# A change to a kernel

A Trainium2 kernel in raw Bass. Each change is traced through the code before it is run; then its result is given, and at the end why.

## The inputs

The reference program's inputs, by name, type and shape:

~~~text
x: float32 [128, 32, 256]
itok_B_1_198: int32 [128]
itok_Bx257_0_4111: int32 [128, 257]
itok_B_37_3939: int32 [128]
L0_cond_weights: float32 [200, 32, 32]
L1_cond_Wq: float32 [256, 256]
L1_cond_Wk: float32 [128, 256]
L1_cond_Wv: float32 [128, 256]
L1_cond_Wo: float32 [256, 256]
L1_cond_q_norm_scale: float32 [32]
L1_cond_k_norm_scale: float32 [32]
L1_cond_k_blocks: float32 [4112, 4, 16, 32]
L1_cond_v_blocks: float32 [4112, 4, 16, 32]
~~~

## The kernel

This version passes the check below. Parts that the changes do not touch are left out, as marked.

~~~python
import numpy as np
import concourse.bass as bass
from concourse import mybir
from contextlib import ExitStack
F32 = mybir.dt.float32
I32 = mybir.dt.int32
ALU = mybir.AluOpType
ACT = mybir.ActivationFunctionType
AX = mybir.AxisListType
P = 128
B, T, D = 128, 32, 256
H, G, HD = 8, 4, 32
H2 = H // G
HALF = HD // 2
BLOCK, WINDOW = 16, 128
NBLK = 257
CACHE = 16 * NBLK
CONDS = 200
EPS = 1e-6
THETA = 10000.0
SCALE = 256.0 ** (-0.5)
BW = G * BLOCK * HD
TOK = G * HD
TPS = P // T
NT = B // TPS
NG = NT // 2
SLOTS = 11
PADDED = 16
BACK = WINDOW // BLOCK
WR = 3
KEYS = SLOTS * BLOCK
CH = KEYS // 2
NW = WR * B
SKIP = 65536.0
BIG = float(2.0 ** 100)
HUGE = 3.0e38
TWO_PI_A, TWO_PI_B = 6.28125, 0.0019350051879882812
TWO_PI_C = float(2 * np.pi - TWO_PI_A - TWO_PI_B)
ROUND = float(1.5 * 2 ** 23)
PI_IN = 3.1415925
def constants():
# ... lines 42 to 44 left out
    row = lambda a: np.tile(np.asarray(a, np.float64).reshape(1, -1), (P, 1))
# ... lines 46 to 70 left out
def build(nc, at, x, cond, table, kv_lens, l0_w, wq, wk, wv, wo, q_scale, k_scale, k_blocks, v_blocks, consts, out):
    with ExitStack() as ctx:
        def sb(name, cols, dt=F32):
            return ctx.enter_context(nc.sbuf_tensor(name, [P, cols], dt))
        def sem(name):
            return ctx.enter_context(nc.semaphore(name))
        l0_rows = nc.dram_tensor("l0_rows", (B, T * HD), F32, kind="Internal").ap()
        new_kv = nc.dram_tensor("new_kv", (B * T, 2 * TOK), F32, kind="Internal").ap()
        upd = [nc.dram_tensor(n, (NW, BW), F32, kind="Internal").ap() for n in ("updated_k", "updated_v")]
        X = sb("x_res", NT * D)
        Q = sb("q_rows", NT * D)
        CST = sb("consts", consts.shape[1])
        WO_T = sb("wo_t", H2 * D)
        RSTD_Q = sb("rstd_q", NT * H)
        small = sb("small", 520)
        ints = sb("ints", 120, I32)
        ARENA = sb("arena", 31744)
        def c(name, a=0, b=None):
            s, n = at[name]
            return CST[:, s + a:s + (n if b is None else b)]
# ... lines 91 to 101 left out
        qk_gain = cut(4 * HD)
        match, miss = cut(SLOTS), cut(SLOTS)
        ss, sd = cut(HD), cut(HD)
# ... lines 105 to 113 left out
        idx_cache, idx_upd = icut(NG), icut(NG)
        def region(s, n):
            return ARENA[:, s:s + n]
        BASE = [[region(4096 * j + 2048 * kv, BW) for kv in range(2)] for j in range(WR)]
        W_RAW = region(0, 1536).rearrange("p (o d) -> p o d", d=D)
        TBL_I = ARENA[:, 1536:1536 + NBLK].bitcast(I32)
        TBL = region(1536 + NBLK, NBLK)
        ANG = [region(2050 + 512 * i, NT * HALF) for i in range(3)]
        EQ = region(3586, WR * NW)
        JUNK = region(4738, NW)
        ROWS = region(5122, 512)
        CAND = region(5634, WR * BLOCK * B).rearrange("p (o j b) -> p o j b", j=WR, b=B)
        DIAG = region(11778, 512)
        MATCHES = region(5634, SLOTS * NW)
        LHS = [region(5634 + 4224 + P * i, P) for i in range(2)]
        R0 = 12288
        MERGE = [region(R0 + 4096 * j, BLOCK * 2 * TOK) for j in range(WR)]
        ROW = region(R0, NT * 2 * TOK).rearrange("p (j c) -> p j c", c=2 * TOK)
        A1 = R0 + 8192
        L0_W = region(A1, NT * HD).rearrange("p (j d) -> p j d", d=HD)
        W_DIAG = [region(A1 + 1024 + P * i, P) for i in range(2)]
        W_QKV = region(A1 + 1280, 2 * 512).rearrange("p (c n) -> p c n", c=2)
        X1S = [region(A1 + 2304 + D * i, D) for i in range(2)]
        X1T = [region(A1 + 2816 + D * i, D) for i in range(2)]
        SQ, TA, TB = (region(24576 + 1024 * i, 1024) for i in range(3))
        TABS = [region(27648 + 1024 * i, NT * HD).rearrange("p (j d) -> p j d", d=HD) for i in range(4)]
        COS_Q, SIN_Q, COS_K, SIN_K = TABS
        KG = [region(2048 * i, BW) for i in range(2)]
        VG = [region(4096 + 2048 * i, BW) for i in range(2)]
        KT = [region(8192 + 2048 * i, BW) for i in range(2)]
        VT = [region(12288 + 2048 * i, BW) for i in range(2)]
        PR = [region(16384 + H * KEYS * i, H * KEYS).rearrange("p (h k) -> p h k", k=KEYS) for i in range(2)]
        PT = [region(19200 + 2048 * i, 2048) for i in range(2)]
        VR = [region(23296 + 1024 * i, 1024) for i in range(2)]
        QD = [region(25344 + 1024 * i, 1024).rearrange("p (h n) -> p h n", n=P) for i in range(2)]
        AT = [region(27392 + D * i, D) for i in range(2)]
        RB = region(27904, D)
        Y = [region(28160 + D * i, D) for i in range(2)]
        R32 = [region(28672 + D * i, D) for i in range(2)]
        QS = [region(29184 + D * i, D) for i in range(2)]
        MASK = [region(29696 + KEYS * i, KEYS) for i in range(2)]
        LOWER = region(30048, KEYS)
        NMAX = [region(30224 + H * i, H) for i in range(2)]
        SUMS = [region(30240 + H * i, H) for i in range(2)]
        PS = [ctx.enter_context(nc.psum_tensor(f"bank{i}", [P, 512], F32)) for i in range(8)]
        S_BANK = ((0, 1, 2, 0), (1, 2, 0, 1))
        S_AGO = ((2, 2, 5, 3), (3, 3, 3, 3))
        O_PS, R_PS, Y_PS = PS[6][:, 0:D], PS[7][:, 0:D], PS[7][:, D:2 * D]
        consts_in, ints_in, w_in, gain_in, l0_got, l0_kept, l0_in = (sem(n) for n in (
            "consts_in", "ints_in", "w_in", "gain_in", "l0_got", "l0_kept", "l0_in"))
        x_in, cond_in = sem("x_in"), sem("cond_in")
        dve_step, pool_step, act_step = sem("dve_step"), sem("pool_step"), sem("act_step")
        spread_rhs, spread_ps, diag_set, rows_ps, rows_set = (sem(n) for n in (
            "spread_rhs", "spread_ps", "diag_set", "rows_ps", "rows_set"))
        cand_set, win_set, base_set, lhs_set, idx_ps, idx_set = (sem(n) for n in (
            "cand_set", "win_set", "base_set", "lhs_set", "idx_ps", "idx_set"))
        turned, kept_w, angles, sines, cosines, gains, tables = (sem(n) for n in (
            "turned", "kept_w", "angles", "sines", "cosines", "gains", "tables"))
        l0_w_set, w_diag_set, l0_done, x1_set, x1_turned, x1t_set, qkv_done, kv_kept = (sem(n) for n in (
            "l0_w_set", "w_diag_set", "l0_done", "x1_set", "x1_turned", "x1t_set", "qkv_done", "kv_kept"))
        k_squared, k_crossed, k_summed, k_root, k_roped, kv_stored = (sem(n) for n in (
            "k_squared", "k_crossed", "k_summed", "k_root", "k_roped", "kv_stored"))
        base_in = [sem(f"base_in{j}") for j in range(WR)]
        won_in = [sem(f"won_in{j}") for j in range(WR)]
        laid_k, laid_v, merged_k, merged_v, upd_stored = (sem(n) for n in (
            "laid_k", "laid_v", "merged_k", "merged_v", "upd_stored"))
        q_squared, q_summed, q_root, q_rstd = (sem(n) for n in ("q_squared", "q_summed", "q_root", "q_rstd"))
        cleared = sem("cleared")
        k_in = [sem(f"k_in{i}") for i in range(2)]
        v_in = [sem(f"v_in{i}") for i in range(2)]
        kt_set, vt_set, q_scaled, qd_set, mask_set = (sem(n) for n in (
            "kt_set", "vt_set", "q_scaled", "qd_set", "mask_set"))
# ... lines 186 to 190 left out
        KC, KN = 4, NT // 4
        QC, QN = 8, NT // 8
        block = ctx.enter_context(nc.Block())
# ... lines 194 to 232 left out
        def _(pool):
            steps = [0]
            def link(ins):
                steps[0] += 1
                ins.then_inc(pool_step, 1)
                pool.wait_ge(pool_step, steps[0])
# ... lines 239 to 245 left out
            pool.tensor_tensor(L0_W, L0_W, c("eye_t").unsqueeze(1).to_broadcast([P, NT, HD]), ALU.add).then_inc(l0_w_set, 1)
            pool.wait_ge(l0_w_set, 1)
            def w_diag(j, slot):
                pool.tensor_tensor(W_DIAG[slot].rearrange("p (s d) -> p s d", s=TPS),
                                   L0_W[:, bass.ds(j, 1), :].to_broadcast([P, TPS, HD]),
                                   c("same_quadrant").rearrange("p (s d) -> p s d", s=TPS),
                                   ALU.mult).then_inc(w_diag_set, 1)
            w_diag(0, 0)
            w_diag(1, 1)
            pool.wait_ge(rows_set, 1)
            per_off = [P, BLOCK, B]
            r_row = ROWS[:, NW:NW + B].unsqueeze(1).to_broadcast(per_off)
            off_col = c("off").unsqueeze(2).to_broadcast(per_off)
            token = c("first_token").unsqueeze(1).to_broadcast(per_off)
            link(pool.tensor_tensor(CAND[:, :, 2, :], off_col, r_row, ALU.subtract))
            link(pool.tensor_tensor(CAND[:, :, 1, :], CAND[:, :, 2, :], token, ALU.add))
            link(pool.tensor_scalar(CAND[:, :, 0, :], CAND[:, :, 2, :], 0.0, None, ALU.is_ge))
            link(pool.tensor_tensor(CAND[:, :, 0, :], CAND[:, :, 0, :], CAND[:, :, 1, :], ALU.mult))
            link(pool.tensor_scalar(CAND[:, :, 2, :], CAND[:, :, 2, :], 0.0, None, ALU.is_lt))
            link(pool.tensor_scalar(CAND[:, :, 1, :], CAND[:, :, 1, :], float(2 * BLOCK), None, ALU.add))
            link(pool.tensor_tensor(CAND[:, :, 2, :], CAND[:, :, 2, :], CAND[:, :, 1, :], ALU.mult))
            pool.tensor_scalar(CAND[:, :, 1, :], CAND[:, :, 1, :], float(BLOCK), None, ALU.subtract).then_inc(cand_set, 1)
            pool.wait_ge(cosines, 1)
            pool.wait_ge(gains, 1)
            sin, cos = (a.rearrange("p (j f) -> p j f", f=HALF) for a in (ANG[1], ANG[2]))
            for tabs, g0 in (((COS_K, SIN_K), 2 * HD), ((COS_Q, SIN_Q), 0)):
                gain = lambda a: qk_gain[:, g0 + a:g0 + a + HALF].unsqueeze(1).to_broadcast([P, NT, HALF])
                for tab, half, trig, g in ((0, 0, cos, 0), (0, 1, cos, HALF), (1, 0, sin, HD + HALF), (1, 1, sin, 0)):
                    pool.tensor_tensor(tabs[tab][:, :, HALF * half:HALF * (half + 1)], trig, gain(g),
                                       ALU.mult).then_inc(tables, 1)
            with pool.Fori(1, NG) as i:
                for u in range(2):
                    pool.wait_ge(l0_done, 2 * i + u - 1)
                    w_diag(2 * i + u, u)
            pool.wait_ge(tables, 8)
            with pool.Fori(0, KC) as n:
                tiles = bass.ds(KN * n, KN)
                k = ROW[:, tiles, 0:TOK]
                pool.wait_ge(kv_kept, KN * (n + 1))
                pool.tensor_tensor(SQ.rearrange("p (j c) -> p j c", c=TOK), k, k, ALU.mult).then_inc(k_squared, 1)
                for half in range(2):
                    for g in range(G):
                        src = ROW[:, tiles, HD * g + HALF * (1 - half):HD * g + HALF * (2 - half)]
                        dst = TB.rearrange("p (j c) -> p j c", c=TOK)[:, :, HD * g + HALF * half:HD * g + HALF * (half + 1)]
                        pool.tensor_tensor(dst, src, SIN_K[:, tiles, HALF * half:HALF * (half + 1)], ALU.mult).then_inc(k_crossed, 1)
                pool.wait_ge(k_roped, n + 1)
# ... lines 292 to 312 left out
            def gather(g):
                for buf, got, cache in ((KG, k_in, k_blocks), (VG, v_in, v_blocks)):
                    pool.indirect_dma_start(buf[g % 2], None, cache.rearrange("n g o d -> n (g o d)"),
                                            bass.IndirectOffsetOnAxis(idx_cache[:, g:g + 1], 0),
                                            bounds_check=CACHE - 1, oob_is_err=False).then_inc(got[g % 2], 16)
                for buf, got, new in ((KG, k_in, upd[0]), (VG, v_in, upd[1])):
                    pool.wait_ge(got[g % 2], 32 * (g // 2) + 16)
                    pool.indirect_dma_start(buf[g % 2], None, new,
                                            bass.IndirectOffsetOnAxis(idx_upd[:, g:g + 1], 0),
                                            bounds_check=NW - 1, oob_is_err=False).then_inc(got[g % 2], 16)
            gather(0)
            gather(1)
            pool.wait_ge(q_rstd, QC)
            for n in range(NT):
                if n >= 2:
# ... lines 328 to 332 left out
                if n % 2 == 1 and n // 2 + 2 < NG:
                    pool.wait_ge(kt_set, n + 1)
                    pool.wait_ge(vt_set, n + 1)
                    gather(n // 2 + 2)
        @block.vector
        def _(dve):
            steps = [0]
            def link(ins):
                steps[0] += 1
                ins.then_inc(dve_step, 1)
                dve.wait_ge(dve_step, steps[0])
# ... lines 344 to 353 left out
            link(dve.tensor_scalar(slot_no, c("slot"), a_f, -float(BACK), ALU.add, ALU.add))
# ... lines 355 to 362 left out
                dve.tensor_scalar(DIAG[:, B * j:B * (j + 1)], c("ident"), blk[:, BACK + j:BACK + j + 1], None,
                                  ALU.mult).then_inc(diag_set, 1)
            dve.tensor_scalar(DIAG[:, NW:NW + B], c("ident"), r_f, None, ALU.mult).then_inc(diag_set, 1)
# ... lines 366 to 388 left out
            link(dve.tensor_tensor(a2, a2, a2, ALU.mult))
            dve.tensor_scalar(a2, a2, -2.0, 1.0, ALU.mult, ALU.add).then_inc(cosines, 1)
            dve.wait_ge(rows_set, 1)
            for j in range(WR):
                dve.tensor_scalar(EQ[:, NW * j:NW * (j + 1)], ROWS[:, 0:NW], blk[:, BACK + j:BACK + j + 1], None,
                                  ALU.is_equal).then_inc(dve_step, 1)
            steps[0] += WR
            dve.wait_ge(dve_step, steps[0])
            dve.wait_ge(cand_set, 1)
            for j in range(WR):
# ... lines 399 to 421 left out
            dve.tensor_copy(idx_cache, PS[6][:, 0:NG]).then_inc(idx_set, 1)
            dve.tensor_copy(idx_upd, PS[6][:, NG:2 * NG]).then_inc(idx_set, 1)
            base = steps[0]
            per = 2
            dve.wait_ge(tables, 8)
            with dve.Fori(0, KC) as n:
                tiles = bass.ds(KN * n, KN)
                ta, tb = (a.rearrange("p (j c) -> p j c", c=TOK) for a in (TA, TB))
                dve.wait_ge(k_squared, n + 1)
                dve.tensor_reduce(ss, SQ.rearrange("p (h d) -> p h d", d=HD), AX.X, ALU.add).then_inc(k_summed, 1)
                for g in range(G):
                    dve.tensor_tensor(ta[:, :, HD * g:HD * (g + 1)], ROW[:, tiles, HD * g:HD * (g + 1)],
                                      COS_K[:, tiles, :], ALU.mult).then_inc(dve_step, 1)
                dve.wait_ge(k_crossed, 8 * n + 8)
                dve.wait_ge(dve_step, base + 6 * n + 4)
                dve.tensor_tensor(TA, TA, TB, ALU.add).then_inc(dve_step, 1)
                dve.wait_ge(k_root, n + 1)
                dve.reciprocal(sd, sd).then_inc(dve_step, 1)
                dve.wait_ge(dve_step, base + 6 * n + 6)
                dve.tensor_tensor(ROW[:, tiles, 0:TOK].rearrange("p j (g d) -> p j g d", d=HD),
                                  TA.rearrange("p (j g d) -> p j g d", g=G, d=HD),
                                  sd.rearrange("p (j g) -> p j g", g=G).unsqueeze(3).to_broadcast([P, KN, G, HD]),
                                  ALU.mult).then_inc(k_roped, 1)
            steps[0] = base + 6 * KC
            dve.wait_ge(kv_stored, 16 * KC)
            for j in range(WR):
                dve.wait_ge(base_in[j], 32)
                dve.tensor_copy(MERGE[j].rearrange("p (o c) -> p o c", o=BLOCK)[:, :, TOK:2 * TOK]
                                .rearrange("p o (g d) -> p g o d", g=G),
                                BASE[j][1].rearrange("p (g o d) -> p g o d", g=G, o=BLOCK)).then_inc(laid_v, 1)
            base = steps[0]
            with dve.Fori(0, QC) as n:
# ... lines 454 to 468 left out
                dve.reciprocal(RSTD_Q[:, bass.ds(QN * H * n, QN * H)], sd).then_inc(q_rstd, 1)
                dve.wait_ge(dve_step, base + 4 * n + 4)
            steps[0] = base + 4 * QC
            for j in range(WR):
# ... lines 473 to 479 left out
            def turn(buf, turned, got, done, g, p, half):
                dve.wait_ge(got[p], 16 * (g - p) + 32)
                cols = slice(BW // 2 * half, BW // 2 * (half + 1))
                dve.transpose(turned[p][:, cols].rearrange("p (g k o) -> p g o k", g=G // 2, o=BLOCK),
                              buf[p][:, cols].rearrange("p (g o d) -> p g o d", g=G // 2, d=HD)).then_inc(done, 1)
# ... lines 485 to 492 left out
            def mask_lower(n):
                dve.tensor_scalar(LOWER, c("neg_dist"), lo[:, bass.ds(n, 1)], 0.0, ALU.add, ALU.max).then_inc(mask_set, 1)
# ... lines 495 to 571 left out
        def _(act):
            for n in range(3):
                act.wait_ge(turned, n + 1)
                if n < 2:
                    act.activation(W_QKV[:, n, :], PS[n][:, :], ACT.Copy).then_inc(kept_w, 1)
                else:
                    act.activation(WO_T[:, :], PS[2][:, :], ACT.Copy).then_inc(kept_w, 1)
# ... lines 579 to 581 left out
            act.activation(ANG[1], ANG[0], ACT.Sin).then_inc(sines, 1)
            act.activation(ANG[2], ANG[0], ACT.Sin, scale=0.5).then_inc(sines, 1)
            def x1(j, slot):
                act.wait_ge(l0_done, j + 1)
                act.activation(X1S[slot], PS[slot][:, 0:D], ACT.Copy).then_inc(x1_set, 1)
                act.activation(X[:, bass.ds(D * j, D)], PS[slot][:, 0:D], ACT.Copy).then_inc(x1_set, 1)
            def turned_x1(j, slot):
                act.wait_ge(x1_turned, j + 1)
                act.activation(X1T[slot], PS[2 + slot][:, 0:D], ACT.Copy).then_inc(x1t_set, 1)
            def keep_qkv(j, slot):
                act.wait_ge(qkv_done, j + 1)
                act.activation(ROW[:, bass.ds(j, 1), :].rearrange("p o c -> p (o c)"), PS[4 + slot][:, D:2 * D], ACT.Copy).then_inc(kv_kept, 1)
                act.activation(Q[:, bass.ds(D * j, D)], PS[4 + slot][:, 0:D], ACT.Copy).then_inc(act_step, 1)
            def root(n, done, got):
                act.wait_ge(got, n + 1)
                act.activation(sd, ss, ACT.Sqrt, bias=c("eps"), scale=1.0 / HD).then_inc(done, 1)
            def chunk(k, last=False):
                for u in range(KN):
                    j, slot = KN * k + u, u % 2
                    turned_x1(j, slot)
                    if not (last and u == KN - 1):
                        x1(j + 1, 1 - slot)
                    keep_qkv(j, slot)
            act.wait_ge(l0_kept, 16)
            x1(0, 0)
            with act.Fori(0, KC - 1) as k:
                chunk(k)
            chunk(KC - 1, last=True)
            for n in range(KC):
                root(n, k_root, k_summed)
# ... lines 612 to 617 left out
            act.wait_ge(act_step, NT)
            def square_q(n):
                act.activation(SQ, Q[:, bass.ds(QN * D * n, QN * D)], ACT.Square).then_inc(q_squared, 1)
            square_q(0)
            with act.Fori(0, QC - 1) as n:
                root(n, q_root, q_summed)
                square_q(n + 1)
            root(QC - 1, q_root, q_summed)
# ... lines 626 to 645 left out
            def stage(n, m):
                b2, loop = m % 2, not isinstance(n, int)
                new, prev, old = loop or n < NT, loop or 1 <= n <= NT, loop or 2 <= n < NT + 2
                for g in range(G):
                    if new and g < 3:
                        exps(n, b2, g)
                    if old and g == 1:
                        keep_r(n - 2)
                    if prev and g in (1, 2):
                        keep_v(n - 1, 1 - b2, g - 1)
                    if prev:
                        keep_p(n - 1, 1 - b2, g)
                if new:
                    exps(n, b2, 3)
# ... lines 660 to 667 left out
        def _(pe):
# ... lines 669 to 684 left out
            def layer0(j, slot):
                pe.wait_ge(w_diag_set, j + 1)
                pe.matmul(PS[slot][:, 0:D], W_DIAG[slot], X[:, bass.ds(D * j, D)], start=True, stop=True).then_inc(l0_done, 1)
            def turn(j, slot):
                pe.wait_ge(x1_set, 2 * j + 2)
                for half in range(2):
                    ins = pe.transpose(PS[2 + slot][:, P * half:P * (half + 1)], X1S[slot][:, P * half:P * (half + 1)], ident)
                ins.then_inc(x1_turned, 1)
            def project(j, slot):
                pe.wait_ge(x1t_set, j + 1)
                for half in range(2):
                    ins = pe.matmul(PS[4 + slot][:, :], X1T[slot][:, P * half:P * (half + 1)], W_QKV[:, half, :],
                                    start=(half == 0), stop=(half == 1))
                ins.then_inc(qkv_done, 1)
            pe.wait_ge(x_in, 32)
            pe.wait_ge(kept_w, 3)
            layer0(0, 0)
            with pe.Fori(0, NG - 1) as i:
                for u in range(2):
                    turn(2 * i + u, u)
                    layer0(2 * i + u + 1, 1 - u)
                    project(2 * i + u, u)
            turn(NT - 2, 0)
            layer0(NT - 1, 1)
            project(NT - 2, 0)
            turn(NT - 1, 1)
            project(NT - 1, 1)
# ... lines 712 to 715 left out
            def keys_of(buf, g, b2):
                return buf[:, 512 * g + 256 * b2:512 * g + 256 * b2 + KEYS]
            def score(n, b2, p, g):
                ago = S_AGO[b2][g]
                if not isinstance(n, int) or 4 * n + g >= ago:
                    pe.wait_ge(masked, 8 * n + 2 * (g - ago + 1))
                for h2 in range(H2):
                    ins = pe.matmul(PS[S_BANK[b2][g]][:, KEYS * h2:KEYS * (h2 + 1)], QD[b2][:, H2 * g + h2, :],
                                    keys_of(KT[p], g, b2), start=True, stop=True)
                ins.then_inc(scored, 1)
# ... lines 726 to 801 left out
def kernel(x, itok_B_1_198, itok_Bx257_0_4111, itok_B_37_3939, L0_cond_weights, L1_cond_Wq, L1_cond_Wk, L1_cond_Wv,
# ... lines 803 to 807 left out
    ins = {
        "x": x, "cond": itok_B_1_198, "table": itok_Bx257_0_4111, "kv_lens": itok_B_37_3939, "l0_w": L0_cond_weights,
        "wq": L1_cond_Wq, "wk": L1_cond_Wk, "wv": L1_cond_Wv, "wo": L1_cond_Wo,
        "q_scale": L1_cond_q_norm_scale, "k_scale": L1_cond_k_norm_scale,
        "k_blocks": L1_cond_k_blocks, "v_blocks": L1_cond_v_blocks, "consts": table,
    }
    arrays = {f"in_{n}": np.ascontiguousarray(a) for n, a in ins.items()}
    aps = {n: nc.dram_tensor(f"in_{n}", a.shape, mybir.dt.from_np(a.dtype), kind="ExternalInput").ap()
           for n, a in ((k[3:], v) for k, v in arrays.items())}
    out = nc.dram_tensor("out", (B, T, D), F32, kind="ExternalOutput").ap()
# ... lines 818 to 820 left out
~~~

## The check

Each version is built for the chip and then run in the instruction-level simulator with its race detector on. The run must end, and the outputs must be finite and agree with the reference within bounds. A version can fail by a data race, a semaphore race, a deadlock, NaN or inf, wrong values, a read of memory that it has not written, or a refusal by the build. The simulator fills memory that was never written with NaN and refuses most reads of bytes that still belong to an earlier tile.

## Change 1, to the kernel above

~~~diff
--- before.py
+++ after.py
@@ -81,7 +81,9 @@
         Q = sb("q_rows", NT * D)
         CST = sb("consts", consts.shape[1])
         WO_T = sb("wo_t", H2 * D)
+        WQ_T = sb("wq_t", 2 * D)[:, :]
         RSTD_Q = sb("rstd_q", NT * H)
+        ROWS = sb("rows", 512)[:, :]
         small = sb("small", 520)
         ints = sb("ints", 120, I32)
         ARENA = sb("arena", 31744)
@@ -121,9 +123,8 @@
         ANG = [region(2050 + 512 * i, NT * HALF) for i in range(3)]
         EQ = region(3586, WR * NW)
         JUNK = region(4738, NW)
-        ROWS = region(5122, 512)
+        DIAG = region(5122, 512)
         CAND = region(5634, WR * BLOCK * B).rearrange("p (o j b) -> p o j b", j=WR, b=B)
-        DIAG = region(11778, 512)
         MATCHES = region(5634, SLOTS * NW)
         LHS = [region(5634 + 4224 + P * i, P) for i in range(2)]
         R0 = 12288
@@ -131,13 +132,17 @@
         ROW = region(R0, NT * 2 * TOK).rearrange("p (j c) -> p j c", c=2 * TOK)
         A1 = R0 + 8192
         L0_W = region(A1, NT * HD).rearrange("p (j d) -> p j d", d=HD)
-        W_DIAG = [region(A1 + 1024 + P * i, P) for i in range(2)]
-        W_QKV = region(A1 + 1280, 2 * 512).rearrange("p (c n) -> p c n", c=2)
-        X1S = [region(A1 + 2304 + D * i, D) for i in range(2)]
-        X1T = [region(A1 + 2816 + D * i, D) for i in range(2)]
+        W_DIAG = [region(A1 + 1024 + P * i, P) for i in range(8)]
+        W_DIAG4 = [region(A1 + 1024 + 512 * i, 512).rearrange("p (j s d) -> p j s d", j=4, s=TPS) for i in range(2)]
+        W_KV = region(A1 + 2048, 2 * D).rearrange("p (c n) -> p c n", c=2)
+        X1S = [region(A1 + 2560 + D * i, D) for i in range(2)]
+        X1T = [region(A1 + 3072 + D * i, D) for i in range(2)]
+        SS_K, SD_K = region(A1 + 3584, NT * G), region(A1 + 3584 + NT * G, NT * G)
         SQ, TA, TB = (region(24576 + 1024 * i, 1024) for i in range(3))
         TABS = [region(27648 + 1024 * i, NT * HD).rearrange("p (j d) -> p j d", d=HD) for i in range(4)]
         COS_Q, SIN_Q, COS_K, SIN_K = TABS
+        XQS = [region(29696 + D * i, D) for i in range(2)]
+        XQT = [region(30208 + D * i, D) for i in range(2)]
         KG = [region(2048 * i, BW) for i in range(2)]
         VG = [region(4096 + 2048 * i, BW) for i in range(2)]
         KT = [region(8192 + 2048 * i, BW) for i in range(2)]
@@ -167,12 +172,14 @@
             "spread_rhs", "spread_ps", "diag_set", "rows_ps", "rows_set"))
         cand_set, win_set, base_set, lhs_set, idx_ps, idx_set = (sem(n) for n in (
             "cand_set", "win_set", "base_set", "lhs_set", "idx_ps", "idx_set"))
-        turned, kept_w, angles, sines, cosines, gains, tables = (sem(n) for n in (
-            "turned", "kept_w", "angles", "sines", "cosines", "gains", "tables"))
-        l0_w_set, w_diag_set, l0_done, x1_set, x1_turned, x1t_set, qkv_done, kv_kept = (sem(n) for n in (
-            "l0_w_set", "w_diag_set", "l0_done", "x1_set", "x1_turned", "x1t_set", "qkv_done", "kv_kept"))
-        k_squared, k_crossed, k_summed, k_root, k_roped, kv_stored = (sem(n) for n in (
-            "k_squared", "k_crossed", "k_summed", "k_root", "k_roped", "kv_stored"))
+        turned, kept_w, angles, sines, cosines, gains, tables_q, tables_k = (sem(n) for n in (
+            "turned", "kept_w", "angles", "sines", "cosines", "gains", "tables_q", "tables_k"))
+        l0_w_set, w_diag_set, l0_done, x1s_set, x1_kept, x1_turned, x1t_set, kv_done, kv_kept = (sem(n) for n in (
+            "l0_w_set", "w_diag_set", "l0_done", "x1s_set", "x1_kept", "x1_turned", "x1t_set", "kv_done", "kv_kept"))
+        k_squared, k_crossed, k_summed, k_added, k_root, k_roped, kv_stored = (sem(n) for n in (
+            "k_squared", "k_crossed", "k_summed", "k_added", "k_root", "k_roped", "kv_stored"))
+        xq_set, xq_turned, xqt_set, q_done, q_kept = (sem(n) for n in (
+            "xq_set", "xq_turned", "xqt_set", "q_done", "q_kept"))
         base_in = [sem(f"base_in{j}") for j in range(WR)]
         won_in = [sem(f"won_in{j}") for j in range(WR)]
         laid_k, laid_v, merged_k, merged_v, upd_stored = (sem(n) for n in (
@@ -190,6 +197,12 @@
         y_sent = [sem(f"y_sent{i}") for i in range(2)]
         KC, KN = 4, NT // 4
         QC, QN = 8, NT // 8
+        def table_parts(cos_tab, sin_tab, g0):
+            sin, cos = (a.rearrange("p (j f) -> p j f", f=HALF) for a in (ANG[1], ANG[2]))
+            return [(tab[:, :, HALF * half:HALF * (half + 1)], trig,
+                     qk_gain[:, g0 + g:g0 + g + HALF].unsqueeze(1).to_broadcast([P, NT, HALF]))
+                    for tab, half, trig, g in ((cos_tab, 0, cos, 0), (cos_tab, 1, cos, HALF),
+                                               (sin_tab, 0, sin, HD + HALF), (sin_tab, 1, sin, 0))]
         block = ctx.enter_context(nc.Block())
         @block.sync
         def _(sp):
@@ -245,50 +258,43 @@
             pool.wait_ge(consts_in, 16)
             pool.tensor_tensor(L0_W, L0_W, c("eye_t").unsqueeze(1).to_broadcast([P, NT, HD]), ALU.add).then_inc(l0_w_set, 1)
             pool.wait_ge(l0_w_set, 1)
-            def w_diag(j, slot):
-                pool.tensor_tensor(W_DIAG[slot].rearrange("p (s d) -> p s d", s=TPS),
-                                   L0_W[:, bass.ds(j, 1), :].to_broadcast([P, TPS, HD]),
-                                   c("same_quadrant").rearrange("p (s d) -> p s d", s=TPS),
+            def w_diag(q):
+                if q >= 2:
+                    pool.wait_ge(l0_done, 4 * (q - 1))
+                wide = [P, 4, TPS, HD]
+                pool.tensor_tensor(W_DIAG4[q % 2], L0_W[:, 4 * q:4 * q + 4, :].unsqueeze(2).to_broadcast(wide),
+                                   c("same_quadrant").rearrange("p (s d) -> p s d", s=TPS).unsqueeze(1).to_broadcast(wide),
                                    ALU.mult).then_inc(w_diag_set, 1)
-            w_diag(0, 0)
-            w_diag(1, 1)
-            pool.wait_ge(rows_set, 1)
-            per_off = [P, BLOCK, B]
-            r_row = ROWS[:, NW:NW + B].unsqueeze(1).to_broadcast(per_off)
-            off_col = c("off").unsqueeze(2).to_broadcast(per_off)
-            token = c("first_token").unsqueeze(1).to_broadcast(per_off)
-            link(pool.tensor_tensor(CAND[:, :, 2, :], off_col, r_row, ALU.subtract))
-            link(pool.tensor_tensor(CAND[:, :, 1, :], CAND[:, :, 2, :], token, ALU.add))
-            link(pool.tensor_scalar(CAND[:, :, 0, :], CAND[:, :, 2, :], 0.0, None, ALU.is_ge))
-            link(pool.tensor_tensor(CAND[:, :, 0, :], CAND[:, :, 0, :], CAND[:, :, 1, :], ALU.mult))
-            link(pool.tensor_scalar(CAND[:, :, 2, :], CAND[:, :, 2, :], 0.0, None, ALU.is_lt))
-            link(pool.tensor_scalar(CAND[:, :, 1, :], CAND[:, :, 1, :], float(2 * BLOCK), None, ALU.add))
-            link(pool.tensor_tensor(CAND[:, :, 2, :], CAND[:, :, 2, :], CAND[:, :, 1, :], ALU.mult))
-            pool.tensor_scalar(CAND[:, :, 1, :], CAND[:, :, 1, :], float(BLOCK), None, ALU.subtract).then_inc(cand_set, 1)
-            pool.wait_ge(cosines, 1)
-            pool.wait_ge(gains, 1)
-            sin, cos = (a.rearrange("p (j f) -> p j f", f=HALF) for a in (ANG[1], ANG[2]))
-            for tabs, g0 in (((COS_K, SIN_K), 2 * HD), ((COS_Q, SIN_Q), 0)):
-                gain = lambda a: qk_gain[:, g0 + a:g0 + a + HALF].unsqueeze(1).to_broadcast([P, NT, HALF])
-                for tab, half, trig, g in ((0, 0, cos, 0), (0, 1, cos, HALF), (1, 0, sin, HD + HALF), (1, 1, sin, 0)):
-                    pool.tensor_tensor(tabs[tab][:, :, HALF * half:HALF * (half + 1)], trig, gain(g),
-                                       ALU.mult).then_inc(tables, 1)
-            with pool.Fori(1, NG) as i:
-                for u in range(2):
-                    pool.wait_ge(l0_done, 2 * i + u - 1)
-                    w_diag(2 * i + u, u)
-            pool.wait_ge(tables, 8)
-            with pool.Fori(0, KC) as n:
-                tiles = bass.ds(KN * n, KN)
+            def table_q(n):
+                pool.tensor_tensor(*table_parts(COS_Q, SIN_Q, 0)[n], ALU.mult).then_inc(tables_q, 1)
+            def key_squares(n):
+                tiles = slice(KN * n, KN * (n + 1))
                 k = ROW[:, tiles, 0:TOK]
                 pool.wait_ge(kv_kept, KN * (n + 1))
+                if n:
+                    pool.wait_ge(k_summed, n)
                 pool.tensor_tensor(SQ.rearrange("p (j c) -> p j c", c=TOK), k, k, ALU.mult).then_inc(k_squared, 1)
+                if n:
+                    pool.wait_ge(k_added, n)
+                k4 = k.rearrange("p j (g d) -> p j g d", d=HD)
+                tb = TB.rearrange("p (j g d) -> p j g d", g=G, d=HD)
                 for half in range(2):
-                    for g in range(G):
-                        src = ROW[:, tiles, HD * g + HALF * (1 - half):HD * g + HALF * (2 - half)]
-                        dst = TB.rearrange("p (j c) -> p j c", c=TOK)[:, :, HD * g + HALF * half:HD * g + HALF * (half + 1)]
-                        pool.tensor_tensor(dst, src, SIN_K[:, tiles, HALF * half:HALF * (half + 1)], ALU.mult).then_inc(k_crossed, 1)
-                pool.wait_ge(k_roped, n + 1)
+                    pool.tensor_tensor(tb[:, :, :, HALF * half:HALF * (half + 1)],
+                                       k4[:, :, :, HALF * (1 - half):HALF * (2 - half)],
+                                       SIN_K[:, tiles, HALF * half:HALF * (half + 1)].unsqueeze(2)
+                                       .to_broadcast([P, KN, G, HALF]), ALU.mult).then_inc(k_crossed, 1)
+            for q in range(8):
+                w_diag(q)
+                if q == 1:
+                    pool.wait_ge(cosines, 1)
+                    pool.wait_ge(gains, 1)
+                if q in (2, 3, 4, 5):
+                    table_q(q - 2)
+                if q == 5:
+                    pool.wait_ge(tables_k, 4)
+                    key_squares(0)
+            for n in range(1, KC):
+                key_squares(n)
             pool.wait_ge(win_set, 1)
             pool.wait_ge(base_set, 1)
             pool.wait_ge(idx_set, 2)
@@ -310,18 +316,18 @@
                 pool.memset(KG[i], 0.0).then_inc(cleared, 1)
                 pool.memset(VG[i], 0.0).then_inc(cleared, 1)
             pool.wait_ge(cleared, 4)
-            def gather(g):
-                for buf, got, cache in ((KG, k_in, k_blocks), (VG, v_in, v_blocks)):
-                    pool.indirect_dma_start(buf[g % 2], None, cache.rearrange("n g o d -> n (g o d)"),
-                                            bass.IndirectOffsetOnAxis(idx_cache[:, g:g + 1], 0),
-                                            bounds_check=CACHE - 1, oob_is_err=False).then_inc(got[g % 2], 16)
-                for buf, got, new in ((KG, k_in, upd[0]), (VG, v_in, upd[1])):
-                    pool.wait_ge(got[g % 2], 32 * (g // 2) + 16)
-                    pool.indirect_dma_start(buf[g % 2], None, new,
-                                            bass.IndirectOffsetOnAxis(idx_upd[:, g:g + 1], 0),
-                                            bounds_check=NW - 1, oob_is_err=False).then_inc(got[g % 2], 16)
-            gather(0)
-            gather(1)
+            def gather(g, buf, got, cache, new):
+                pool.indirect_dma_start(buf[g % 2], None, cache.rearrange("n g o d -> n (g o d)"),
+                                        bass.IndirectOffsetOnAxis(idx_cache[:, g:g + 1], 0),
+                                        bounds_check=CACHE - 1, oob_is_err=False).then_inc(got[g % 2], 16)
+                pool.wait_ge(got[g % 2], 32 * (g // 2) + 16)
+                pool.indirect_dma_start(buf[g % 2], None, new,
+                                        bass.IndirectOffsetOnAxis(idx_upd[:, g:g + 1], 0),
+                                        bounds_check=NW - 1, oob_is_err=False).then_inc(got[g % 2], 16)
+            keys, values = (KG, k_in, k_blocks, upd[0]), (VG, v_in, v_blocks, upd[1])
+            for g in range(2):
+                gather(g, *keys)
+                gather(g, *values)
             pool.wait_ge(q_rstd, QC)
             for n in range(NT):
                 if n >= 2:
@@ -330,10 +336,13 @@
                                    q3[:, n, :].rearrange("p (h d) -> p h d", d=HD),
                                    RSTD_Q[:, H * n:H * (n + 1)].unsqueeze(2).to_broadcast([P, H, HD]),
                                    ALU.mult).then_inc(q_scaled, 1)
-                if n % 2 == 1 and n // 2 + 2 < NG:
-                    pool.wait_ge(kt_set, n + 1)
-                    pool.wait_ge(vt_set, n + 1)
-                    gather(n // 2 + 2)
+                if n // 2 + 2 < NG:
+                    if n % 2 == 0:
+                        pool.wait_ge(kt_set, n + 2)
+                        gather(n // 2 + 2, *keys)
+                    else:
+                        pool.wait_ge(vt_set, n + 1)
+                        gather(n // 2 + 2, *values)
         @block.vector
         def _(dve):
             steps = [0]
@@ -388,13 +397,24 @@
             dve.wait_ge(sines, 2)
             link(dve.tensor_tensor(a2, a2, a2, ALU.mult))
             dve.tensor_scalar(a2, a2, -2.0, 1.0, ALU.mult, ALU.add).then_inc(cosines, 1)
+            dve.wait_ge(cosines, 1)
+            for part in table_parts(COS_K, SIN_K, 2 * HD):
+                dve.tensor_tensor(*part, ALU.mult).then_inc(tables_k, 1)
             dve.wait_ge(rows_set, 1)
+            per_off = [P, BLOCK, B]
+            r_row = ROWS[:, NW:NW + B].unsqueeze(1).to_broadcast(per_off)
+            first, second, third = (CAND[:, :, j, :] for j in range(WR))
+            link(dve.tensor_tensor(third, c("off").unsqueeze(2).to_broadcast(per_off), r_row, ALU.subtract))
+            link(dve.tensor_tensor(second, third, c("first_token").unsqueeze(1).to_broadcast(per_off), ALU.add))
+            link(dve.scalar_tensor_tensor(first, third, 0.0, second, ALU.is_ge, ALU.mult))
+            link(dve.tensor_scalar(second, second, float(2 * BLOCK), None, ALU.add))
+            link(dve.scalar_tensor_tensor(third, third, 0.0, second, ALU.is_lt, ALU.mult))
+            link(dve.tensor_scalar(second, second, float(BLOCK), None, ALU.subtract))
             for j in range(WR):
                 dve.tensor_scalar(EQ[:, NW * j:NW * (j + 1)], ROWS[:, 0:NW], blk[:, BACK + j:BACK + j + 1], None,
                                   ALU.is_equal).then_inc(dve_step, 1)
             steps[0] += WR
             dve.wait_ge(dve_step, steps[0])
-            dve.wait_ge(cand_set, 1)
             for j in range(WR):
                 for o in range(BLOCK):
                     link(dve.tensor_tensor_reduce(
@@ -421,36 +441,26 @@
             dve.wait_ge(idx_ps, 1)
             dve.tensor_copy(idx_cache, PS[6][:, 0:NG]).then_inc(idx_set, 1)
             dve.tensor_copy(idx_upd, PS[6][:, NG:2 * NG]).then_inc(idx_set, 1)
+            for n in range(KC):
+                k4 = ROW[:, KN * n:KN * (n + 1), 0:TOK].rearrange("p j (g d) -> p j g d", d=HD)
+                wide = [P, KN, G, HD]
+                dve.wait_ge(k_squared, n + 1)
+                dve.tensor_reduce(SS_K[:, HD * n:HD * (n + 1)], SQ.rearrange("p (h d) -> p h d", d=HD), AX.X,
+                                  ALU.add).then_inc(k_summed, 1)
+                link(dve.tensor_tensor(TA.rearrange("p (j g d) -> p j g d", g=G, d=HD), k4,
+                                       COS_K[:, KN * n:KN * (n + 1), :].unsqueeze(2).to_broadcast(wide), ALU.mult))
+                dve.wait_ge(k_crossed, 2 * n + 2)
+                dve.tensor_tensor(k4, TA.rearrange("p (j g d) -> p j g d", g=G, d=HD),
+                                  TB.rearrange("p (j g d) -> p j g d", g=G, d=HD), ALU.add).then_inc(k_added, 1)
+                dve.wait_ge(k_added, n + 1)
+            dve.wait_ge(k_root, 1)
+            link(dve.reciprocal(SD_K, SD_K))
+            for n in range(KC):
+                k4 = ROW[:, KN * n:KN * (n + 1), 0:TOK].rearrange("p j (g d) -> p j g d", d=HD)
+                dve.tensor_tensor(k4, k4, SD_K[:, HD * n:HD * (n + 1)].rearrange("p (j g) -> p j g", g=G)
+                                  .unsqueeze(3).to_broadcast([P, KN, G, HD]), ALU.mult).then_inc(k_roped, 1)
             base = steps[0]
-            per = 2
-            dve.wait_ge(tables, 8)
-            with dve.Fori(0, KC) as n:
-                tiles = bass.ds(KN * n, KN)
-                ta, tb = (a.rearrange("p (j c) -> p j c", c=TOK) for a in (TA, TB))
-                dve.wait_ge(k_squared, n + 1)
-                dve.tensor_reduce(ss, SQ.rearrange("p (h d) -> p h d", d=HD), AX.X, ALU.add).then_inc(k_summed, 1)
-                for g in range(G):
-                    dve.tensor_tensor(ta[:, :, HD * g:HD * (g + 1)], ROW[:, tiles, HD * g:HD * (g + 1)],
-                                      COS_K[:, tiles, :], ALU.mult).then_inc(dve_step, 1)
-                dve.wait_ge(k_crossed, 8 * n + 8)
-                dve.wait_ge(dve_step, base + 6 * n + 4)
-                dve.tensor_tensor(TA, TA, TB, ALU.add).then_inc(dve_step, 1)
-                dve.wait_ge(k_root, n + 1)
-                dve.reciprocal(sd, sd).then_inc(dve_step, 1)
-                dve.wait_ge(dve_step, base + 6 * n + 6)
-                dve.tensor_tensor(ROW[:, tiles, 0:TOK].rearrange("p j (g d) -> p j g d", d=HD),
-                                  TA.rearrange("p (j g d) -> p j g d", g=G, d=HD),
-                                  sd.rearrange("p (j g) -> p j g", g=G).unsqueeze(3).to_broadcast([P, KN, G, HD]),
-                                  ALU.mult).then_inc(k_roped, 1)
-            steps[0] = base + 6 * KC
-            dve.wait_ge(kv_stored, 16 * KC)
-            for j in range(WR):
-                dve.wait_ge(base_in[j], 32)
-                dve.tensor_copy(MERGE[j].rearrange("p (o c) -> p o c", o=BLOCK)[:, :, TOK:2 * TOK]
-                                .rearrange("p o (g d) -> p g o d", g=G),
-                                BASE[j][1].rearrange("p (g o d) -> p g o d", g=G, o=BLOCK)).then_inc(laid_v, 1)
-            base = steps[0]
-            with dve.Fori(0, QC) as n:
+            def rotate_q(n):
                 tiles = bass.ds(QN * n, QN)
                 qt = q3[:, tiles, :].rearrange("p j (h d) -> p j h d", d=HD)
                 ta, tb = (a.rearrange("p (j h d) -> p j h d", j=QN, h=H) for a in (TA, TB))
@@ -468,6 +478,17 @@
                 dve.wait_ge(q_root, n + 1)
                 dve.reciprocal(RSTD_Q[:, bass.ds(QN * H * n, QN * H)], sd).then_inc(q_rstd, 1)
                 dve.wait_ge(dve_step, base + 4 * n + 4)
+            dve.wait_ge(tables_q, 4)
+            rotate_q(0)
+            rotate_q(1)
+            dve.wait_ge(kv_stored, 16 * KC)
+            for j in range(WR):
+                dve.wait_ge(base_in[j], 32)
+                dve.tensor_copy(MERGE[j].rearrange("p (o c) -> p o c", o=BLOCK)[:, :, TOK:2 * TOK]
+                                .rearrange("p o (g d) -> p g o d", g=G),
+                                BASE[j][1].rearrange("p (g o d) -> p g o d", g=G, o=BLOCK)).then_inc(laid_v, 1)
+            with dve.Fori(2, QC) as n:
+                rotate_q(n)
             steps[0] = base + 4 * QC
             for j in range(WR):
                 dve.wait_ge(won_in[j], 16 * BLOCK)
@@ -570,59 +591,86 @@
                 stage(n, n % 4, n // 4)
         @block.scalar
         def _(act):
-            for n in range(3):
-                act.wait_ge(turned, n + 1)
-                if n < 2:
-                    act.activation(W_QKV[:, n, :], PS[n][:, :], ACT.Copy).then_inc(kept_w, 1)
-                else:
-                    act.activation(WO_T[:, :], PS[2][:, :], ACT.Copy).then_inc(kept_w, 1)
+            for half in range(2):
+                act.wait_ge(turned, half + 1)
+                act.activation(WQ_T[:, D * half:D * (half + 1)], PS[half][:, 0:D], ACT.Copy).then_inc(kept_w, 1)
+                act.activation(W_KV[:, half, :], PS[half][:, D:2 * D], ACT.Copy).then_inc(kept_w, 1)
+            act.wait_ge(turned, 3)
+            act.activation(WO_T[:, :], PS[2][:, :], ACT.Copy).then_inc(kept_w, 1)
             act.wait_ge(rows_ps, 1)
             act.activation(ROWS, PS[7][:, :], ACT.Copy).then_inc(rows_set, 1)
             act.wait_ge(angles, 1)
             act.activation(ANG[1], ANG[0], ACT.Sin).then_inc(sines, 1)
             act.activation(ANG[2], ANG[0], ACT.Sin, scale=0.5).then_inc(sines, 1)
-            def x1(j, slot):
+            def stage_x1(j, slot):
                 act.wait_ge(l0_done, j + 1)
-                act.activation(X1S[slot], PS[slot][:, 0:D], ACT.Copy).then_inc(x1_set, 1)
-                act.activation(X[:, bass.ds(D * j, D)], PS[slot][:, 0:D], ACT.Copy).then_inc(x1_set, 1)
+                act.activation(X1S[slot], PS[slot][:, 0:D], ACT.Copy).then_inc(x1s_set, 1)
+            def keep_x1(j, slot):
+                act.activation(X[:, bass.ds(D * j, D)], PS[slot][:, 0:D], ACT.Copy).then_inc(x1_kept, 1)
             def turned_x1(j, slot):
                 act.wait_ge(x1_turned, j + 1)
                 act.activation(X1T[slot], PS[2 + slot][:, 0:D], ACT.Copy).then_inc(x1t_set, 1)
-            def keep_qkv(j, slot):
-                act.wait_ge(qkv_done, j + 1)
-                act.activation(ROW[:, bass.ds(j, 1), :].rearrange("p o c -> p (o c)"), PS[4 + slot][:, D:2 * D], ACT.Copy).then_inc(kv_kept, 1)
-                act.activation(Q[:, bass.ds(D * j, D)], PS[4 + slot][:, 0:D], ACT.Copy).then_inc(act_step, 1)
-            def root(n, done, got):
-                act.wait_ge(got, n + 1)
-                act.activation(sd, ss, ACT.Sqrt, bias=c("eps"), scale=1.0 / HD).then_inc(done, 1)
-            def chunk(k, last=False):
-                for u in range(KN):
-                    j, slot = KN * k + u, u % 2
+            def keep_kv(j, slot):
+                act.wait_ge(kv_done, j + 1)
+                act.activation(ROW[:, bass.ds(j, 1), :].rearrange("p o c -> p (o c)"), PS[4 + slot][:, 0:D],
+                               ACT.Copy).then_inc(kv_kept, 1)
+            def tiles8(k):
+                for u in range(8):
+                    j, slot = 8 * k + u, u % 2
+                    static = isinstance(k, int)
                     turned_x1(j, slot)
-                    if not (last and u == KN - 1):
-                        x1(j + 1, 1 - slot)
-                    keep_qkv(j, slot)
-            act.wait_ge(l0_kept, 16)
-            x1(0, 0)
-            with act.Fori(0, KC - 1) as k:
-                chunk(k)
-            chunk(KC - 1, last=True)
-            for n in range(KC):
-                root(n, k_root, k_summed)
+                    if not static or j + 1 < NT:
+                        stage_x1(j + 1, 1 - slot)
+                        keep_x1(j + 1, 1 - slot)
+                    if not static or j:
+                        keep_kv(j - 1, 1 - slot)
+            stage_x1(0, 0)
+            keep_x1(0, 0)
+            tiles8(0)
+            with act.Fori(1, NT // 8 - 1) as k:
+                tiles8(k)
+            tiles8(NT // 8 - 1)
+            keep_kv(NT - 1, 1)
+            def stage_xq(j, slot):
+                act.activation(XQS[slot], X[:, bass.ds(D * j, D)], ACT.Copy).then_inc(xq_set, 1)
+            def turned_xq(j, slot):
+                act.wait_ge(xq_turned, j + 1)
+                act.activation(XQT[slot], PS[2 + slot][:, 0:D], ACT.Copy).then_inc(xqt_set, 1)
+            def keep_q(j, slot):
+                act.wait_ge(q_done, j + 1)
+                act.activation(Q[:, bass.ds(D * j, D)], PS[4 + slot][:, 0:D], ACT.Copy).then_inc(q_kept, 1)
+            def root_q(n):
+                act.wait_ge(q_summed, n + 1)
+                act.activation(sd, ss, ACT.Sqrt, bias=c("eps"), scale=1.0 / HD).then_inc(q_root, 1)
+            def chunk_q(n):
+                for u in range(QN):
+                    j, slot = QN * n + u, u % 2
+                    turned_xq(j, slot)
+                    if not isinstance(j, int) or j + 1 < NT:
+                        stage_xq(j + 1, 1 - slot)
+                    if u:
+                        keep_q(j - 1, 1 - slot)
+                keep_q(QN * n + QN - 1, 1)
+                if not isinstance(n, int) or n:
+                    root_q(n - 1)
+                act.wait_ge(q_kept, QN * n + QN)
+                act.activation(SQ, Q[:, bass.ds(QN * D * n, QN * D)], ACT.Square).then_inc(q_squared, 1)
+            act.wait_ge(x1_kept, NT)
+            act.wait_ge(k_added, KC)
+            act.activation(SD_K, SS_K, ACT.Sqrt, bias=c("eps"), scale=1.0 / HD).then_inc(k_root, 1)
+            stage_xq(0, 0)
+            chunk_q(0)
+            chunk_q(1)
             act.wait_ge(kv_stored, 16 * KC)
             for j in range(WR):
                 act.wait_ge(base_in[j], 32)
                 act.activation(MERGE[j].rearrange("p (o c) -> p o c", o=BLOCK)[:, :, 0:TOK]
                                .rearrange("p o (g d) -> p g o d", g=G),
                                BASE[j][0].rearrange("p (g o d) -> p g o d", g=G, o=BLOCK), ACT.Copy).then_inc(laid_k, 1)
-            act.wait_ge(act_step, NT)
-            def square_q(n):
-                act.activation(SQ, Q[:, bass.ds(QN * D * n, QN * D)], ACT.Square).then_inc(q_squared, 1)
-            square_q(0)
-            with act.Fori(0, QC - 1) as n:
-                root(n, q_root, q_summed)
-                square_q(n + 1)
-            root(QC - 1, q_root, q_summed)
+            with act.Fori(2, QC - 1) as n:
+                chunk_q(n)
+            chunk_q(QC - 1)
+            root_q(QC - 1)
             for j in range(WR):
                 act.wait_ge(won_in[j], 16 * BLOCK)
                 act.activation(BASE[j][0].rearrange("p (g o d) -> p g o d", g=G, o=BLOCK),
@@ -682,37 +730,49 @@
             pe.matmul(PS[6][:, 0:2 * NT], c("token_of_seq"), by_tile, start=True, stop=True).then_inc(spread_ps, 1)
             pe.wait_ge(diag_set, 4)
             pe.matmul(PS[7][:, :], c("ones"), DIAG, start=True, stop=True).then_inc(rows_ps, 1)
-            def layer0(j, slot):
-                pe.wait_ge(w_diag_set, j + 1)
-                pe.matmul(PS[slot][:, 0:D], W_DIAG[slot], X[:, bass.ds(D * j, D)], start=True, stop=True).then_inc(l0_done, 1)
-            def turn(j, slot):
-                pe.wait_ge(x1_set, 2 * j + 2)
-                for half in range(2):
-                    ins = pe.transpose(PS[2 + slot][:, P * half:P * (half + 1)], X1S[slot][:, P * half:P * (half + 1)], ident)
-                ins.then_inc(x1_turned, 1)
-            def project(j, slot):
-                pe.wait_ge(x1t_set, j + 1)
-                for half in range(2):
-                    ins = pe.matmul(PS[4 + slot][:, :], X1T[slot][:, P * half:P * (half + 1)], W_QKV[:, half, :],
-                                    start=(half == 0), stop=(half == 1))
-                ins.then_inc(qkv_done, 1)
+            def layer0(k, u):
+                if u % 4 == 0:
+                    pe.wait_ge(w_diag_set, 2 * k + u // 4 + 1)
+                pe.matmul(PS[u % 2][:, 0:D], W_DIAG[u % 8], X[:, bass.ds(D * (8 * k + u), D)], start=True, stop=True).then_inc(l0_done, 1)
+            def tiles8(k):
+                for u in range(8):
+                    j, slot = 8 * k + u, u % 2
+                    pe.wait_ge(x1s_set, j + 1)
+                    for half in range(2):
+                        ins = pe.transpose(PS[2 + slot][:, P * half:P * (half + 1)], X1S[slot][:, P * half:P * (half + 1)], ident)
+                    ins.then_inc(x1_turned, 1)
+                    if not isinstance(k, int) or j + 1 < NT:
+                        layer0(k, u + 1)
+                    pe.wait_ge(x1t_set, j + 1)
+                    for half in range(2):
+                        ins = pe.matmul(PS[4 + slot][:, 0:D], X1T[slot][:, P * half:P * (half + 1)], W_KV[:, half, :],
+                                        start=(half == 0), stop=(half == 1))
+                    ins.then_inc(kv_done, 1)
             pe.wait_ge(x_in, 32)
-            pe.wait_ge(kept_w, 3)
+            pe.wait_ge(kept_w, 5)
             layer0(0, 0)
-            with pe.Fori(0, NG - 1) as i:
-                for u in range(2):
-                    turn(2 * i + u, u)
-                    layer0(2 * i + u + 1, 1 - u)
-                    project(2 * i + u, u)
-            turn(NT - 2, 0)
-            layer0(NT - 1, 1)
-            project(NT - 2, 0)
-            turn(NT - 1, 1)
-            project(NT - 1, 1)
+            with pe.Fori(0, NT // 8 - 1) as k:
+                tiles8(k)
+            tiles8(NT // 8 - 1)
             pe.wait_ge(lhs_set, 1)
             for i in range(2):
                 ins = pe.matmul(PS[6][:, NG * i:NG * (i + 1)], LHS[i], c("in_group"), start=True, stop=True)
             ins.then_inc(idx_ps, 1)
+            def turn_xq(j, slot):
+                pe.wait_ge(xq_set, j + 1)
+                for half in range(2):
+                    ins = pe.transpose(PS[2 + slot][:, P * half:P * (half + 1)], XQS[slot][:, P * half:P * (half + 1)], ident)
+                ins.then_inc(xq_turned, 1)
+            def project_q(j, slot):
+                pe.wait_ge(xqt_set, j + 1)
+                for half in range(2):
+                    ins = pe.matmul(PS[4 + slot][:, 0:D], XQT[slot][:, P * half:P * (half + 1)],
+                                    WQ_T[:, D * half:D * (half + 1)], start=(half == 0), stop=(half == 1))
+                ins.then_inc(q_done, 1)
+            with pe.Fori(0, NT // 2) as i:
+                for u in range(2):
+                    turn_xq(2 * i + u, u)
+                    project_q(2 * i + u, u)
             def keys_of(buf, g, b2):
                 return buf[:, 512 * g + 256 * b2:512 * g + 256 * b2 + KEYS]
             def score(n, b2, p, g):
~~~

### Trace

1. The hunks in order.
- Buffers: `WQ_T` (512 columns) and `ROWS` (512) become tensors of their own.
- Arena: `DIAG` moves to 5122. `W_DIAG` becomes 8 slots with the `W_DIAG4` views. `W_KV`, `X1S`, `X1T`, `SS_K`, `SD_K` are placed after A1. `XQS`/`XQT` lie at 29696 and 30208.
- Semaphores: `tables`, `x1_set`, `qkv_done` are split or renamed; `k_added` and the `xq`/`q` set are new. `table_parts` is a helper.
- Pool: four diagonals per instruction, Q tables, merged key products, keys and values gathered separately.
- Vector: K tables, `CAND`, key loop in two passes, `rotate_q`.
- Scalar and PE: K/V projection first, Q projection later; banks 0-5.

2. Layout. NT=32, A1=20480. `W_DIAG` 21504-22528, `W_KV` to 23040, `X1S` to 23552, `X1T` to 24064, `SS_K` to 24192, `SD_K` to 24320, below `SQ` at 24576. `DIAG` 5122-5634 sits between `JUNK` and `CAND`. Named buffers without `consts` come to 50560 columns, 202240 bytes. About 208 KiB is usable, leaving about 2,650 columns for `consts`. Its width is in left-out lines, so the total cannot be formed; the visible names are mostly at most 176 columns wide.

3. Diagonals. `w_diag(q)` for q>=2 waits `l0_done` 4(q-1), exactly the four tiles of group q-2. PE's `layer0(k, u)` waits 2k+u//4+1: k=0,u=0 gives 1; u=4 gives 2; `layer0(0, 8)` gives 3 and reads `W_DIAG[0]` with X tile 8. In k=3, u=7 makes j+1=32 and stops. Eight increments serve a largest wait of 8. The W operands have three free dimensions, which the three-pattern tensor form takes.

4. Banks 0-5 in the first loop. Does `layer0` of tile j+1 overwrite bank (j+1)%2 before `keep_x1(j-1)` read it? PE has passed `x1s_set` j+1, from `stage_x1(j)`, queued after `keep_x1(j-1)`. The Trainium skill's PSUM page calls ScalarE's queue strict FIFO, and the old `project` relied on the same chain for the Q copy. Does `project` j overwrite bank 4+slot before `keep_kv(j-2)`? That copy is issued in trip j-1, ahead of `turned_x1(j)`, whose `x1t_set` PE awaits. `X1T[slot]` is rewritten only after `keep_kv(j-2)` waited `kv_done` j-1. `X1S` is guarded by `x1_turned`. Middle trip k=2,u=7: tile 24 is staged and tile 22 kept. Last: `keep_kv(31, 1)`.

5. Removed `act.wait_ge(l0_kept, 16)`. `L0_W` is loaded from rows that were kept first, then added, made diagonal and multiplied before `l0_done` lets ScalarE write X or ROW. The load itself is in left-out lines, but reading `l0_rows` requires that order.

6. Tables. VectorE writes `COS_K`, `SIN_K` after `cosines`, with no wait on `gains`. Who writes `qk_gain`? That line is left out. The scalar lines before the tile loop are now fully visible and hold no gain write. The printed Pool lines show none either, and Pool waits both `cosines` and `gains`. An earlier VectorE write fits, but is not proved. VectorE reads `COS_K` later without waiting `tables_k`, but `k_squared` follows Pool's `wait_ge(tables_k, 4)`. Pool's `COS_Q` parts are awaited through `tables_q` 4.

7. `CAND` on VectorE: third=off-r; second=third+token; first=(third>=0)*second; second+32; third=(third<0)*second; second-16. The same values as the eight Pool steps, each linked. `ROWS` is read after `rows_set`; `cand_set` has no remaining printed use.

8. Keys. Pool chunk 0 waits `kv_kept` 8 and `tables_k` 4; at q=5, diagonals through tile 23 exist, so PE and ScalarE reach tile 8. Chunk 1 waits `k_summed` 1, which VectorE gives only after `idx_ps`. PE needs all tiles for that, and `w_diag(7)` precedes chunk 1 on Pool, so no cycle. `SQ` is reused after `k_summed` n, `TB` after `k_added` n. The in-place ROW write waits `k_crossed` 2n+2, behind both Pool products and the square. `SS_K` slices are 32n to 32n+32, last 96-128. ScalarE reads them after `k_added` 4; the reduces precede that add on VectorE's FIFO. `SD_K` is waited by `k_root` 1 and linked.

9. Base loads land on 0-12288, over ANG. Have Pool's reads of ANG finished? The four `table_q` precede `key_squares(0)`, whose `k_squared` leads to `k_summed` and back to Pool before `win_set`. VectorE's own ANG reads are covered by `tables_k` 4.

10. Q path. `XQS`/`XQT` overwrite `COS_K`. Scalar waits `k_added` 4, past the last `COS_K` multiply. Order: turned(j), stage(j+1), keep(j-1); at chunk end keep(4n+3,1). PE writes bank 4+slot for j after `xqt_set` j+1, behind `keep_q(j-2)`. Chunk 2: turned(8), stage(9), then turned(9), stage(10), keep(8). `root_q(n-1)` waits `q_summed` n before `SQ` is rewritten. Totals: 32 `q_kept`, 8 `q_root`. `MASK` over `XQS` is written after `rotate_q(7)`, which follows `q_kept` 32.

11. Cycle at the merge? VectorE in `rotate_q(1)` waits `q_root` 2, given in `chunk_q(2)`, after ScalarE waits `kv_stored` 64 and `base_in`. Those need `k_roped` and the index work, all earlier on VectorE; `laid_k` does not need `laid_v`. `dve_step` values continue from one `base`, since `laid_v` uses its own semaphore. No cycle forms in the printed lines.

12. Merge region 20480-24576 covers `W_KV`, `X1T`, `SD_K`. Their last readers precede `k_roped`, and `kv_stored` follows those.

13. Gathers. Keys at even n wait `kt_set` n+2: at n=0 both halves of group 0, then group 2 into `KG[0]`. At n=2 the wait is 4, met when group 1 is turned. Could VectorE need `q_scaled` 4 before that? Group 1's keys serve score 2, while only the query of tile 3 is withheld. The stage order is left out; nothing printed puts tile 3's query before those keys. Values keep their old wait. The threshold 32(g//2)+16 is unchanged, and increments on one semaphore stay serial.

14. Removed names (`per`, `act_step` counts) could be used in left-out lines; none printed does so.

15. Weighing. The riskiest access is `XQS`/`XQT` over `COS_K`, closed by `act.wait_ge(k_added, KC)`; next is the K table's read of `qk_gain`, whose writer is unseen. No printed line yields a fault, so the forecast is a pass, with the remaining risk in the unseen gain write and in the gather order.

Verdict before the run: it passes the check (chance of passing: 83 in 100).

### Result

The version passed the check.

## Why change 1 passed

A near version deadlocked:

~~~text
DeadlockException: Deadlock detected!
simulate(): machine quiescent with 60 timeline(s) still parked — deadlock:
  core 0 I-153: parked on SemWait { wait: SyncWait { sync_type: semaphore, id: 142, ant_name: Some("k_summed"), wait_mode: sem_ge_imm, wait_value: Some(1), wait_reg: None }, receive_overhead_ns: 35 }
  core 0 I-2019: parked on SemWait { wait: SyncWait { sync_type: semaphore, id: 133, ant_name: Some("l0_done"), wait_mode: sem_ge_imm, wait_value: Some(29), wait_reg: None }, receive_overhead_ns: 8 }
[cut]
~~~

From that version to this one:

~~~diff
--- before.py
+++ after.py
@@ -291,9 +291,8 @@
                 if q in (2, 3, 4, 5):
                     table_q(q - 2)
-                if q in (4, 6):
-                    if q == 4:
-                        pool.wait_ge(tables_k, 4)
-                    key_squares(q // 2 - 2)
-            for n in range(2, KC):
+                if q == 5:
+                    pool.wait_ge(tables_k, 4)
+                    key_squares(0)
+            for n in range(1, KC):
                 key_squares(n)
             pool.wait_ge(win_set, 1)
~~~

The place that could most easily break is Pool's first reuse of `SQ`. `key_squares(1)` runs `pool.wait_ge(k_summed, n)`. VectorE increments `k_summed` only in its key loop, which comes after `dve.wait_ge(idx_ps, 1)`. PE gives `idx_ps` after its whole tile loop, and that loop needs `w_diag_set` at 8, so all eight `w_diag` calls. Here `for n in range(1, KC):` stands after `for q in range(8):`, so `w_diag(7)` is already issued when Pool waits. `key_squares(0)` can stay inside because its `if n:` waits are skipped. It needs only `kv_kept` 8 and `tables_k` 4.

The near version called `key_squares(q // 2 - 2)` at q 6, hence `key_squares(1)` before `w_diag(7)`. Seven diagonal groups cover 28 tiles. The message matches: one instruction is parked on `k_summed` 1, and one on `l0_done` 29, which is `stage_x1(28)`. PE's `layer0` for tile 28 needs `w_diag_set` 8; that PE wait is not in the uncut text, but follows from the code. The cycle is Pool, VectorE, PE, Pool. The rule comes from the code: a wait in one engine's stream must not precede work on which its increment depends.

The trace in hindsight. The forecast was right. Step 8 decided it: it named the chain from `k_summed` through `idx_ps` to all tiles and closed it with "`w_diag(7)` precedes chunk 1 on Pool". That is the cycle of the near version. Steps 5, 6, 13 and 14 rested in part on left-out lines. For this simulated run the result settles the doubts about the writer of `qk_gain`, the room left for `consts`, and the order of the key gathers against the unseen stage order. The chip was not run.

To carry over. When work with a buffer-reuse wait is interleaved into a producer's loop on one engine, follow that wait's increment through the other engines, and check that it needs no later trip of the same loop.
